# Gated cross-attention with two routed mixture-of-experts feed-forward layers

A Trainium2 kernel in Tile, and a series of changes to it. Each change is traced through the code, then its result is given.

The kernel keeps 2048 token rows in sixteen SBUF tiles `xs` and runs a top-k cross-attention, a 32-way expert layer, a head-wise cross-attention and an 8-expert layer. Between the layers, rows pass through DRAM tiles such as `y_dram`, `slot_dram` and `h4_dram`, from which GpSimd gathers or into which it scatters by index. The middle part is cut into Python generators (`sums4`, `norm4`, `stage3`, `route4`, `plan4` and others), and the string `ORDER` says which generator is advanced next. Engines named in a `manual_schedule` issue their instructions in that traced order, while the remaining engines are placed by Tile's scheduler. Tile adds the semaphore waits, and a tile whose tag has no free slot waits for the last readers of an older tile of that tag.

## The inputs

The reference program's inputs, by name, type and shape:

~~~text
x: float32 [4, 512, 512]
ctx_2048: float32 [4, 64, 512]
itok_Sx4_0_63: int32 [512, 4]
g_xattn: float32 [2]
g_ffn: float32 [2]
L0_xattn_desc_router: float32 [64, 512]
L0_xattn_W_q: float32 [512, 512]
L0_xattn_b_q: float32 [512]
L0_ffn_gate_w: float32 [32, 512]
L0_ffn_bias: float32 [32]
L0_ffn_w_gate: float32 [32, 256, 512]
L0_ffn_w_up: float32 [32, 256, 512]
L0_ffn_w_down: float32 [32, 512, 256]
L0_ffn_sg: float32 [256, 512]
L0_ffn_su: float32 [256, 512]
L0_ffn_sd: float32 [512, 256]
L1_ffn_router_w: float32 [8, 512]
L1_ffn_gate_w: float32 [8, 512, 352]
L1_ffn_up_w: float32 [8, 512, 352]
L1_ffn_down_w: float32 [8, 352, 512]
L1_ffn_s_gate_w: float32 [512, 704]
L1_ffn_s_gate_b: float32 [704]
L1_ffn_s_up_w: float32 [512, 704]
L1_ffn_s_up_b: float32 [704]
L1_ffn_s_down_w: float32 [704, 512]
L1_ffn_s_down_b: float32 [512]
~~~

## The kernel

This version passes the check below. Parts that the changes do not touch are left out, as marked.

~~~python
import math
from contextlib import ExitStack
import concourse.bass as bass
import concourse.tile as tile
from concourse import mybir
from concourse._compat import with_exitstack
from concourse.masks import make_identity
F32 = mybir.dt.float32
I32 = mybir.dt.int32
AF = mybir.ActivationFunctionType
ALU = mybir.AluOpType
AX = mybir.AxisListType
PSUM = bass.MemoryType.PSUM
DRAM = bass.MemoryType.DRAM
P = 128
B, S, D = 4, 512, 512
T = B * S
NT = T // P
TB = S // P
DC = D // P
N = 64
KSET = 4
HEADS = 16
HD = D // HEADS
# ... lines 25 to 27 left out
HC = CAP - P
NT2 = 3 * E0 // 2
NSLOT = E0 * CAP
E1, I1 = 8, 352
NT4 = (2 * T + E1 * (P - 1)) // P
NTS = 2 * T // P + E1 // 2
NCOL4 = E1 * T // P
FETCH = [K0] * 9 + [5, 4, 3, 3, 3, 2, 2]
NROW = 9
ORDER = """
e2 k e2 s e2*2 s*4 e2*2 s*4 e3 s k s e3 s e2 s e2 s*6 n2 e3*2 s*2 e3 s e3 n2*2 t2 s e3 n2*2 s e3 s t2*3 l2 s*8
d2 s*3 d2 l2*2 q s*2 d2 s d2 a0 s d2*2 s*2 a0 a1 s a0 d2*2 s*4 d2 a0*2 d2 s*2 a0 s k a1 s*7 n0*4 s t0*2 n0
t0*2 a1 l0 s l0 s*2 d0 l0 s r0 a1 s*3 d0 a1*2 n3 s r0 d0*2 s*2 d0 n3*3 s r0 n3 s d0 r0 s d0 t3 d0 t3 s*5 n1
t3*2 r0*4 n1 d0 n1*3 l3 t1*4 l3 l1*2 l3 d3 r0 l1 d0 r1 p r1*3 d3*2 r1 d3*3 r1*4 p d3 p*2 w d1 d3 w d1 p d3*2
d1*3 p*2 d1*4 p d1
"""
NYK = 7
NW = 3
WROW = 2 * DC * I1
IS = [2 * P + P // 2, 3 * P]
GROUPS = [[TB * b + g for b in range(B)] for g in range(TB)]
EARLY = 2
PLACE = {t: (g, j) for g, ts in enumerate(GROUPS) for j, t in enumerate(ts)}
EPS = 1e-5
BIG = 3.0e38
SENT = -3.3e38
HIT = 3.3e38
EXP = [1.000000032258689, 0.4999999419164143, 0.16666430800008777, 0.041668004726484326,
       0.008374195651311374, 0.0013843606757282282]
ATANH = [2.0000000079251326, 0.6666631453227477, 0.4002491838338203, 0.2796046659571802,
         0.28179035143824765]
@with_exitstack
def flamingo_gated(
    ctx: ExitStack,
    tc: tile.TileContext,
    x, xT, ctxs, kblk, vblk, itok, g_xattn, g_ffn,
    descT, w_q, b_q,
    gate0T, bias0, wgu0, wd0, wsgu0, wsd0,
    gate1T, wgu1, wd1, wsgu1a, wsgu1b, wsd1, sgb1, sub1, sdb1,
    out,
):
    nc = tc.nc
    V, A, G, PE = nc.vector, nc.scalar, nc.gpsimd, nc.tensor
    const = ctx.enter_context(tc.tile_pool(name="const", bufs=1))
    dram = ctx.enter_context(tc.tile_pool(name="dram", bufs=1, space=DRAM))
    sm = ctx.enter_context(tc.tile_pool(name="sm", bufs=2))
    work = ctx.enter_context(tc.tile_pool(name="work", bufs=2))
    ps_t = ctx.enter_context(tc.tile_pool(name="ps_t", bufs=2, space=PSUM))
    ps = ctx.enter_context(tc.tile_pool(name="ps", bufs=2, space=PSUM))
    h_dram = dram.tile([T, D + E0], F32, name="h_dram")
    y_dram = dram.tile([NSLOT + P, D], F32, name="y_dram")
    cnt_dram = dram.tile([(NT + 1) * E0, P], F32, name="cnt_dram")
    h4_dram = dram.tile([T, D], F32, name="h4_dram")
    slot_dram = dram.tile([E1 * T, 2], F32, name="slot_dram")
    y4_dram = dram.tile([2 * T, D], F32, name="y4_dram")
    xs = [const.tile([P, D], F32, name=f"x{t}") for t in range(NT)]
    lnT = [const.tile([P, DC, S], F32, name=f"lnT{g}") for g in range(B)]
    descT_sb = const.tile([P, DC, N], F32, name="descT_sb")
    nc.sync.dma_start(out=descT_sb, in_=descT)
    wq_sb = []
    for ec in range(DC):
        wq = work.tile([P, D], F32, name=f"wq{ec}", tag="row", bufs=NROW)
        nc.sync.dma_start(out=wq, in_=w_q[ec * P : (ec + 1) * P, :])
        wq_sb.append(wq)
    itok_sb = const.tile([P, TB, KSET], I32, name="itok_sb")
    nc.sync.dma_start(out=itok_sb, in_=itok.rearrange("(s p) k -> p s k", p=P))
    bq_sb = const.tile([P, DC], F32, name="bq_sb")
    nc.sync.dma_start(out=bq_sb, in_=b_q)
    gx = const.tile([P, 2], F32, name="gx")
    nc.sync.dma_start(out=gx, in_=g_xattn.partition_broadcast(P))
    gf = const.tile([P, 2], F32, name="gf")
    nc.sync.dma_start(out=gf, in_=g_ffn.partition_broadcast(P))
    ctx_sb = const.tile([P, B // 2, D], F32, name="ctx_sb")
    gate0_sb = const.tile([P, DC, E0], F32, name="gate0_sb")
    bias0_sb = const.tile([P, E0], F32, name="bias0_sb")
    gate1_sb = const.tile([P, DC, E1], F32, name="gate1_sb")
    for g in range(B):
        if g % 2 == 0:
            for h in range(2):
                nc.sync.dma_start(out=lnT[g + h], in_=xT[g + h])
        for t in GROUPS[g]:
            nc.sync.dma_start(out=xs[t], in_=x[t * P : (t + 1) * P, :])
        if g == 0:
# ... lines 111 to 117 left out
    ident = const.tile([P, P], F32, name="ident")
    make_identity(nc, ident)
    ones = const.tile([P, P], F32, name="ones")
    V.memset(ones, 1.0)
    tri = const.tile([P, P], F32, name="tri")
# ... lines 123 to 126 left out
    inv_n = const.tile([P, P], F32, name="inv_n")
    V.memset(inv_n, 1.0 / N)
    tokid = const.tile([P, NT], I32, name="tokid")
    G.iota(tokid, pattern=[[P, NT]], base=0, channel_multiplier=1)
    tok1 = const.tile([P, NT], F32, name="tok1")
    G.tensor_scalar(tok1, tokid, 1.0, None, ALU.add)
    scope12 = ExitStack()
    sm12 = scope12.enter_context(tc.tile_pool(name="sm12", bufs=1))
    tri1 = sm12.tile([P, P], F32, name="tri1")
    G.tensor_tensor(tri1, tri, ident, ALU.add)
    ident2 = sm12.tile([P, N], F32, name="ident2")
    G.tensor_tensor(ident2, ident[:, :N], ident[:, N:], ALU.add)
    iota_i = sm12.tile([P, N], I32, name="iota_i")
    G.iota(iota_i, pattern=[[1, N]], base=0, channel_multiplier=0)
    iota_f = sm12.tile([P, N], F32, name="iota_f")
    G.tensor_copy(iota_f, iota_i)
    NQ = NT2 // 3
    slot_no = const.tile([P, NQ, 3], F32, name="slot_no")
    for r in range(3):
        G.tensor_scalar(
            slot_no[:, :, r], tok1[:, 0:1].to_broadcast([P, NQ]), -1.0 + (P if r == 1 else 0), None, ALU.add
        )
    G.tensor_scalar(slot_no[HC:, :, 1], slot_no[HC:, :, 1], -float(HC), None, ALU.add)
    odd = const.tile([P, NQ, 3], F32, name="odd")
# ... lines 151 to 153 left out
    expert_i = sm12.tile([P, NQ, 3], I32, name="expert_i")
    G.iota(expert_i, pattern=[[2, NQ], [0, 3]], base=0, channel_multiplier=0)
    expert = const.tile([P, NQ, 3], F32, name="expert")
    G.tensor_copy(expert, expert_i)
    G.tensor_tensor(expert, expert, odd, ALU.add)
    neg4e = const.tile([P, NQ, 3], F32, name="neg4e")
    G.tensor_scalar(neg4e, expert, -float(P // E0), None, ALU.mult)
    zrow_i = sm12.tile([P, NQ, 2], I32, name="zrow_i")
    G.iota(zrow_i, pattern=[[-3 * P, NQ], [-2 * P, 2]], base=NSLOT, channel_multiplier=1)
    zrow = sm12.tile([P, NQ, 2], F32, name="zrow")
    G.tensor_copy(zrow, zrow_i)
    back = sm12.tile([P, NQ, 2], F32, name="back")
    G.memset(back, 0.0)
    G.memset(back[:, :, 1], float(CAP))
    wbuf = [const.tile([P, WROW + 3 * D], F32, name=f"wbuf{w}") for w in range(NW)]
    def rsqrt_near(y, w, a):
        q = w[1]
        V.tensor_scalar(y.bitcast(I32), a.bitcast(I32), -0.5, 1597463007.0, ALU.mult, ALU.add)
        V.tensor_tensor(w[0], y, y, ALU.mult)
        V.tensor_tensor(w[0], w[0], a, ALU.mult)
        V.tensor_scalar(q, w[0], 0.375, -1.25, ALU.mult, ALU.add)
        V.tensor_tensor(q, q, w[0], ALU.mult)
        V.scalar_tensor_tensor(y, q, 1.875, y, ALU.add, ALU.mult)
    def rsqrt(a, n, tag):
        y = sm.tile([P, n], F32, name=f"rs_{tag}", tag=f"rs_{n}")
        w = sm.tile([P, 2, n], F32, name=f"rw_{tag}", tag=f"rw_{n}")
        rsqrt_near(y, (w[:, 0], w[:, 1]), a)
        w = w[:, 0]
        V.tensor_tensor(w, y, y, ALU.mult)
        V.scalar_tensor_tensor(w, w, -0.5, a, ALU.mult, ALU.mult)
        V.scalar_tensor_tensor(y, w, 1.5, y, ALU.add, ALU.mult)
        return y
    def exp_parts(e, c, m, q):
        magic = 12582912.0
        V.tensor_scalar(c, c, -87.0, None, ALU.max)
        V.tensor_scalar(m, c, 1.4426950408889634, magic, ALU.mult, ALU.add)
        V.tensor_scalar(m, m, magic, None, ALU.subtract)
        V.scalar_tensor_tensor(c, m, -0.693359375, c, ALU.mult, ALU.add)
        V.scalar_tensor_tensor(c, m, 2.12194440e-4, c, ALU.mult, ALU.add)
        V.tensor_scalar(q, c, EXP[-1], None, ALU.mult)
        for a in EXP[-2::-1]:
            V.scalar_tensor_tensor(q, q, a, c, ALU.add, ALU.mult)
        V.tensor_scalar(c.bitcast(I32), m, 127.0, 8388608.0, ALU.add, ALU.mult)
        V.scalar_tensor_tensor(e, q, 1.0, c, ALU.add, ALU.mult)
    def exp_neg(e, a, n, tag):
        m = sm.tile([P, n], F32, name=f"em_{tag}", tag=f"em_{tag}")
        q = sm.tile([P, n], F32, name=f"eq_{tag}", tag=f"eq_{tag}")
        exp_parts(e, a, m, q)
    def transposed(dst, src, name, part=slice(0, P)):
        pt = ps_t.tile([P, DC, P], F32, name=name, tag="pt")
        for c in range(DC):
            PE.transpose(pt[:, c, :], src[:, c * P : (c + 1) * P], ident)
        A.copy(dst, pt[:, :, part])
    def top_picks(s, k, width, v8, rep, mr):
        n = s.shape[1]
        for j in range(n):
            V.max(out=v8[:, j, :], in_=s[:, j, :width])
        V.tensor_copy(rep[:, :, :k], v8[:, :, :k])
        for j in range(n):
            V.match_replace(
                out=mr[:, j, :], in_to_replace=rep[:, j, :], in_values=s[:, j, :], imm_value=HIT
            )
    before = ExitStack()
    ENG = mybir.EngineType
    before.enter_context(tc.manual_schedule(engines={ENG.PE, ENG.DVE, ENG.Activation}))
    inv_sqrt_d = 1.0 / math.sqrt(D)
    NP = 2 * TB
    def tiles2(p):
        return [GROUPS[2 * p + a][k] for k in range(B) for a in range(2)]
    zero = work.tile([P, D], F32, name="zero", tag="row", bufs=NROW)
    G.memset(zero, 0.0)
    full = sm12.tile([E0, P], F32, name="full")
    G.memset(full, float(4 * T))
    nc.sync.dma_start(out=cnt_dram[NT * E0 :, :], in_=full)
    nc.sync.dma_start(out=y_dram[NSLOT:, :], in_=zero)
    nc.sync.dma_start(out=slot_dram.rearrange("(c p) k -> c (p k)", p=P), in_=zero[:, : 2 * P])
    chain = sm12.tile([P, 7, NP * E0], F32, name="chain")
    flat = chain.rearrange("p a n -> p (a n)")
    itok_f = sm12.tile([P, TB, KSET], F32, name="itok_f")
    V.tensor_copy(itok_f, itok_sb)
    mask, bm = chain[:, 0, :].rearrange("p (g n) -> p g n", n=N), sm12.tile([P, TB, N], F32, name="bm")
    for g in range(TB):
        V.tensor_scalar(mask[:, g, :], iota_f, itok_f[:, g, 0:1], None, ALU.is_equal)
        for k in range(1, KSET):
            V.scalar_tensor_tensor(
                mask[:, g, :], iota_f, itok_f[:, g, k : k + 1], mask[:, g, :], ALU.is_equal, ALU.max
            )
    V.tensor_scalar(bm, mask, 1.0, BIG, ALU.subtract, ALU.mult)
    pm = ps.tile([P, D], F32, name="pm", tag="g")
    for ec in range(2):
# ... lines 244 to 248 left out
    pb = ps.tile([1, N], F32, name="pb", tag="u")
# ... lines 250 to 253 left out
    msum = sm12.tile([P, 1], F32, name="msum")
    mrow = work.tile([P, D], F32, name="mrow", tag="sg")
# ... lines 256 to 258 left out
    bq_desc = sm12.tile([1, N], F32, name="bq_desc")
    V.tensor_copy(bq_desc, pb)
    pmt = ps.tile([P, DC + 1, N], F32, name="pmt", tag="u")
# ... lines 262 to 264 left out
    mT = sm12.tile([P, DC, N], F32, name="mT")
    A.copy(mT, pmt[:, :DC, :])
    V.scalar_tensor_tensor(
        mask, pmt[:, None, DC, :].to_broadcast([P, TB, N]), inv_sqrt_d, mask, ALU.mult, ALU.mult
    )
    V.tensor_tensor(bm, bm, mask, ALU.add)
    s1 = sm12.tile([P, NP, N + 6], F32, name="s1")
    G.memset(s1[:, :, N:], SENT)
    v1, rep1 = [sm12.tile([P, NP, 8], F32, name=n) for n in ("v1", "rep1")]
    G.memset(rep1, SENT)
    PARTS = [[0], [1], [2, 3]]
    stats1, scores1, wa1, gates1 = {}, {}, {}, {}
    def tiles1(u):
        return [t for g in PARTS[u] for t in GROUPS[g]]
    def look1(u):
        n = len(tiles1(u))
        s6 = sm12.tile([P, n, 6], F32, name=f"s61_{u}", tag="s61")
        mv = stats1[u] = sm12.tile([P, n, 2], F32, name=f"mv1_{u}", tag=f"mv1_{u}")
        for j, t in enumerate(tiles1(u)):
            V.bn_stats(s6[:, j, :], xs[t])
            V.bn_aggr(mv[:, j, :], s6[:, j, :])
    def score1(p):
        pss = ps.tile([P, S], F32, name=f"pss{p}", tag="g")
# ... lines 288 to 293 left out
        sT = work.tile([P, S], F32, name=f"sT{p}", tag="sg")
        A.copy(sT, pss)
        scores1[p] = ps_t.tile([P, B, 2 * N], F32, name=f"pst{p}", tag="pt")
        for k in range(B):
            PE.transpose(scores1[p][:, k, :], sT[:, k * P : (k + 1) * P], ident)
    def pick1(u):
        na = len(PARTS[u])
        n = B * na
        a = sm12.tile([P, 5, n], F32, name=f"a1_{u}", tag="a1", bufs=2)
# ... lines 303 to 323 left out
        wa = wa1[u] = sm12.tile([P, n, N], F32, name=f"wa{u}", tag=f"wa{n}")
# ... lines 325 to 328 left out
    norms2 = [sm12.tile([P, 5, NP], F32, name=f"n2_{p}") for p in range(2)]
    def mix1(u):
# ... lines 331 to 333 left out
        pw = ps_t.tile([P, na, 2, P], F32, name=f"pw{u}", tag="pt")
# ... lines 335 to 338 left out
        wT = work.tile([P, 2, 2, P], F32, name=f"wT{u}", tag="xnT", bufs=3)
        A.copy(wT[:, :na], pw)
        def sums(kk, a):
            for r in range(2):
                k = 2 * kk + r
                j, i = B * a + k, 2 * k + off + a
                t = tiles1(u)[j]
                po = ps.tile([P, D], F32, name=f"po1_{t}", tag="ou"[(kk * na + a) % 2])
                h = slice(r * N, (r + 1) * N)
                PE.matmul(po, lhsT=wT[h, a, kk, :], rhs=ctx_sb[h, kk, :], start=True, stop=True)
                V.scalar_tensor_tensor(
                    xs[t], po, gates1[u][:, j : j + 1], xs[t], ALU.mult, ALU.add, accum_out=a5[:, 4, i : i + 1]
                )
        def means(c):
            V.tensor_scalar(a5[:, 0, c], a5[:, 4, c], -1.0 / D, None, ALU.mult)
        def squares(i):
            t = tiles2(p)[i]
            sq = work.tile([P, S], F32, name=f"sq{t}", tag="sg")
            A.activation(sq, xs[t], AF.Square, bias=a5[:, 0, i : i + 1], accum_out=a5[:, 1, i : i + 1])
# ... lines 358 to 366 left out
    def cols(t):
        g, j = PLACE[t]
        return lnT[g][:, :, j * P : (j + 1) * P]
    def norm2(p):
        nm, ss, va, nb, _ = [norms2[p][:, j, :] for j in range(5)]
        V.tensor_scalar(va, ss, 1.0 / D, EPS, ALU.mult, ALU.add)
        rs = rsqrt(va, NP, f"b{p}")
        V.tensor_tensor(nb, nm, rs, ALU.mult)
        norms2[p] = rs, nb
    def turn2(p):
        rs, nb = norms2[p]
        for j, t in enumerate(tiles2(p)):
            h = work.tile([P, D], F32, name=f"h{t}", tag="row", bufs=NROW)
            V.tensor_scalar(h, xs[t], rs[:, j : j + 1], nb[:, j : j + 1], ALU.mult, ALU.add)
            nc.sync.dma_start(out=h_dram[t * P : (t + 1) * P, :D], in_=h)
            transposed(cols(t), h, f"pth{t}")
    lgs = {}
    def logits2(p):
        pl = ps.tile([P, S], F32, name=f"pl{p}", tag="u")
# ... lines 386 to 391 left out
        lT = work.tile([P, S], F32, name=f"lT{p}", tag="sg")
        A.copy(lT[: 2 * E0, :], pl[: 2 * E0, :])
        plt = ps_t.tile([P, B, 2 * E0], F32, name=f"plt{p}", tag="pt")
        for k in range(B):
            PE.transpose(plt[:, k, :], lT[: 2 * E0, k * P : (k + 1) * P], ident[: 2 * E0, : 2 * E0])
        lgs[p] = sm12.tile([P, NP * E0], F32, name=f"lg{p}", tag="lg", bufs=2)
        A.copy(lgs[p], plt.rearrange("p k e -> p (k e)"))
    s2 = sm12.tile([P, NP, E0 + 2], F32, name="s2")
    G.memset(s2[:, :, E0:], SENT)
    v2, rep2 = [sm12.tile([P, NP, 8], F32, name=n) for n in ("v2", "rep2")]
    G.memset(rep2, SENT)
    sel2 = sm12.tile([P, B, TB, E0], F32, name="sel2")
    rows2 = sm12.tile([P, B, TB, E0], F32, name="rows2")
    G.memset(rows2[:, :, 0, :], 0.0)
    def gate2(p):
# ... lines 407 to 442 left out
        r = sm12.tile([P, NP], F32, name=f"r2_{p}", tag="r2")
# ... lines 444 to 446 left out
        wts = sm12.tile([P, B, 2, E0], F32, name=f"wts{p}", tag="wts")
# ... lines 448 to 453 left out
    def load_w0(w, wgu_d, wd_d):
        wgu = wbuf[w % NW][:, : 2 * DC * I0].rearrange("p (c i) -> p c i", c=DC)
        wd = wbuf[w % NW][:, 2 * DC * I0 :][:, : I0 // P * D].rearrange("p (c d) -> p c d", d=D)
        nc.sync.dma_start(out=wgu, in_=wgu_d)
        nc.sync.dma_start(out=wd, in_=wd_d)
        return wgu, wd
    lim = const.tile([P, 2], F32, name="lim")
# ... lines 461 to 464 left out
    def shared0(g, wgu, wd, early):
        it = work.tile([P, I0 // P, S], F32, name=f"it0s_{g}", tag="it")
        for ic in range(I0 // P):
            pg = ps.tile([P, S], F32, name=f"pg0s_{g}_{ic}", tag="g")
            pu = ps.tile([P, S], F32, name=f"pu0s_{g}_{ic}", tag="u")
# ... lines 470 to 477 left out
            sg = work.tile([P, 512], F32, name=f"sg0s_{g}_{ic}", tag="sg")
# ... lines 479 to 487 left out
        for j, t in enumerate(GROUPS[g]):
            po = ps.tile([P, D], F32, name=f"po0s_{t}", tag="o")
# ... lines 490 to 501 left out
    def run(steps):
        for _ in steps:
            pass
# ... lines 505 to 540 left out
    upto = sm12.tile([P, B + 1, E0], F32, name="upto")
    G.memset(upto[:, 0, :], 0.0)
    row_sum = sm12.tile([P, B, E0], F32, name="row_sum")
# ... lines 544 to 547 left out
    ptot = ps.tile([P, NT, E0], F32, name="ptot", tag="g")
# ... lines 549 to 552 left out
    pcnt = ps.tile([P, B, P], F32, name="pcnt", tag="u")
# ... lines 554 to 556 left out
    counts = work.tile([P, B, P], F32, name="counts", tag="row", bufs=NROW)
    A.copy(counts, pcnt)
    nc.sync.dma_start(out=cnt_dram[: NT * E0, :].rearrange("(k p) t -> p k t", p=P), in_=counts)
    ppos = ps.tile([P, NT, E0], F32, name="ppos", tag="o")
# ... lines 561 to 563 left out
    in_tile = sm12.tile([P, 2, E0], F32, name="in_tile")
# ... lines 565 to 567 left out
    lookf = sm12.tile([P, NQ, 3], F32, name="lookf")
# ... lines 569 to 572 left out
    look2 = const.tile([P, NT2], I32, name="look2")
    V.tensor_copy(look2, lookf.rearrange("p q r -> p (q r)"))
    tok2 = const.tile([P, NT2], F32, name="tok2")
# ... lines 576 to 580 left out
    get2 = const.tile([P, NT2], I32, name="get2")
    rows_of = const.tile([P, NT, 8], I32, name="rows_of")
    key2, kept2 = [
        chain[:, j : j + 2, :].rearrange("p a n -> p (a n)").rearrange("p (t e) -> p t e", e=E0) for j in (2, 4)
    ]
    back_, zrow_ = [
        v.rearrange("p q s -> p (q s)")[:, None, :].to_broadcast([P, NT, E0]) for v in (back, zrow)
    ]
    V.scalar_tensor_tensor(key2, ppos, float(P), back_, ALU.is_ge, ALU.mult)
    V.tensor_tensor(key2, key2, ppos, ALU.subtract)
    V.scalar_tensor_tensor(
        kept2, ppos, float(CAP), sel2.rearrange("p k j e -> p (k j) e"), ALU.is_lt, ALU.mult
# ... lines 593 to 597 left out
    by_hand = ExitStack()
    by_hand.enter_context(tc.manual_schedule(engines={ENG.PE, ENG.DVE}))
    loop = ExitStack()
    loop.enter_context(tc.manual_schedule(engines={ENG.Pool, ENG.SP}))
    def views4(w):
        wgu = wbuf[w % NW][:, :WROW].rearrange("p (a c i) -> p a c i", a=2, c=DC)
        return wgu, wbuf[w % NW][:, WROW:].rearrange("p (c d) -> p c d", d=D)
    chunks = [(0, P), (P, P), (2 * P, I1 - 2 * P)]
    def views_s4(u, w):
        gu, d = wbuf[w % NW][:, : 2 * DC * IS[u]], wbuf[w % NW][:, 2 * DC * IS[u] :]
        return gu.rearrange("p (a c i) -> p a c i", a=2, c=DC), d[:, : (3 - u) * D].rearrange("p (c d) -> p c d", d=D)
    def load_shared4(u, w):
        wgu, wd = views_s4(u, w)
        nc.sync.dma_start(out=wgu, in_=(wsgu1a, wsgu1b)[u])
        nc.sync.dma_start(out=wd[:, 0:2, :], in_=wsd1[u * IS[0] :, :][: 2 * P, :].rearrange("(c p) d -> p c d", p=P))
        if u == 0:
            for h in range(2):
                nc.sync.dma_start(out=wd[h * N : (h + 1) * N, 2, :], in_=wsd1[2 * P : IS[0], :])
    W4 = 2 + E0
    W5 = W4 + 1 + NTS
    weights, rows0, xbTs, sgs, its = {}, {}, {}, {}, {}
    def parts0(i):
        q, r = divmod(i, 3)
        if r == 1:
            return [(slice(0, HC), 2 * q), (slice(HC, P), 2 * q + 1)]
        return [(slice(0, P), 2 * q + r // 2)]
    def weights0(i):
        for _, e in parts0(i):
            if e not in weights:
                weights[e] = load_w0(1 + e, wgu0[e], wd0[e])
    FIND = [range(0, 2), range(2, 4)] + [range(i, i + 4) for i in range(4, NT2, 4)]
    found = {}
    def find0(k):
        found[k] = work.tile([P, 4, P], F32, name=f"found{k}", tag="xn")
# ... lines 632 to 641 left out
    def count0(k):
        c, n, f = slice(FIND[k][0], FIND[k][-1] + 1), len(FIND[k]), found.pop(k)
        V.tensor_tensor(f[:, :n], f[:, :n], slots2[:, c, None].to_broadcast([P, n, P]), ALU.is_le)
        tok = tok2[:, c]
        ct = sm.tile([P, 4], F32, name=f"ct{k}", tag="ct")
        V.tensor_reduce(ct[:, :n], f[:, :n], AX.X, ALU.add)
        V.tensor_tensor(tok, tok, ct[:, :n], ALU.add)
        V.tensor_scalar(get2[:, c], tok, float(T - 1), None, ALU.min)
    def get0(i):
        rows0[i] = work.tile([P, D + E0], F32, name=f"xb{i}", tag="row", bufs=NROW)
        G.indirect_dma_start(
            out=rows0[i],
            out_offset=None,
            in_=h_dram[:, :],
            in_offset=bass.IndirectOffsetOnAxis(ap=get2[:, i : i + 1], axis=0),
            bounds_check=T - 1,
            oob_is_err=False,
        )
    def in0(i):
        xbTs[i] = work.tile([P, DC, P], F32, name=f"xbT{i}", tag="xnT", bufs=3)
        transposed(xbTs[i], rows0[i], f"ptb{i}")
    def up0(i):
        xbT, xb = xbTs.pop(i), rows0.pop(i)
        gu = ps.tile([P, 2 * I0], F32, name=f"gu{i}", tag="g")
# ... lines 666 to 671 left out
        sg = work.tile([P, 512], F32, name=f"sgb{i}", tag="sg")
# ... lines 673 to 678 left out
    def turn0(i):
        pt = ps.tile([P, I0 // P, P], F32, name=f"ptj{i}", tag="u")
        sg = sgs.pop(i)
        for ic in range(I0 // P):
            PE.transpose(pt[:, ic, :], sg[:, ic * P : (ic + 1) * P], ident)
        its[i] = work.tile([P, I0 // P, P], F32, name=f"itb{i}", tag="it")
        A.copy(its[i], pt)
    def down0(i):
        it = its.pop(i)
        po = ps.tile([P, D], F32, name=f"pob{i}", tag="o")
# ... lines 689 to 694 left out
        y = work.tile([P, D], F32, name=f"y{i}", tag="row", bufs=NROW)
        V.tensor_copy(y, po)
        return y
    def mean3(b):
        pmn = ps.tile([P, D], F32, name=f"pmn{b}", tag="o")
        h = slice(b % 2 * N, (b % 2 + 1) * N)
        PE.matmul(pmn, lhsT=inv_n[h, :], rhs=ctx_sb[h, b // 2, :], start=True, stop=True)
        for t in range(b * TB, (b + 1) * TB):
            n = N if t % TB == TB - 1 else P
            V.scalar_tensor_tensor(xs[t][:n, :], pmn[:n, :], gx[:n, 1:2], xs[t][:n, :], ALU.mult, ALU.add)
# ... lines 705 to 715 left out
    k2 = sm12.tile([P, NT, 8], F32, name="k2")
# ... lines 717 to 720 left out
    over = sm12.tile([P, len(some)], F32, name="over")
    for j, t in enumerate(some):
        V.tensor_scalar(over[:, j : j + 1], k2[:, t, FETCH[t] : FETCH[t] + 1], 0.0, None, ALU.is_gt)
    beyond = const.tile([P, 1], I32, name="beyond")
    in0(0)
# ... lines 726 to 728 left out
    for i in range(NT2):
# ... lines 730 to 748 left out
        if i == B:
            pov = ps.tile([P, len(some)], F32, name="pov", tag="o")
            PE.matmul(pov, lhsT=ones, rhs=over, start=True, stop=True)
            n_over = sm12.tile([P, 1], F32, name="n_over")
# ... lines 753 to 757 left out
    c4 = ctx.enter_context(tc.tile_pool(name="c4", bufs=1))
    sm4 = ctx.enter_context(tc.tile_pool(name="sm4", bufs=2))
    scope3 = ExitStack()
    between = scope3.enter_context(tc.tile_pool(name="between", bufs=1))
    TURN = [2, 0, 3, 1]
    FIRST = [6, 2, 14, 10, 3, 11, 15, 7, 0, 4, 8, 12, 5, 1, 9, 13]
    T2 = 2 * TB
    s4, mr4 = [[c4.tile([P, T2, E1 + 6], F32, name=f"{n}_{i}") for i in range(2)] for n in ("s4", "mr4")]
    v84, rep4 = [[c4.tile([P, T2, 8], F32, name=f"{n}_{i}") for i in range(2)] for n in ("v84", "rep4")]
    sel4 = [c4.tile([P, T2, E1], F32, name=f"sel4_{i}") for i in range(2)]
# ... lines 768 to 770 left out
    prior4 = c4.tile([P, NT + 1, E1], F32, name="prior4")
    G.memset(prior4[:, 0, :], 0.0)
    base_i = c4.tile([P, E1], I32, name="base_i")
    G.iota(base_i, pattern=[[-T, E1]], base=E1 * T, channel_multiplier=0)
    base4 = c4.tile([P, E1], F32, name="base4")
    G.tensor_copy(base4, base_i)
    ent = c4.tile([P, NT, 2, 2], F32, name="ent")
    ent_i = c4.tile([P, NT, 2], I32, name="ent_i")
    for i in range(2):
        for k in range(2):
            g, g2 = TURN[2 * i : 2 * i + 2]
            G.iota(
                ent_i[:, i * T2 : (i + 1) * T2, k].rearrange("p (g j) -> p g j", g=2),
                pattern=[[(g2 - g) * P, 2], [TB * P, TB]], base=1 + k * T + g * P, channel_multiplier=1,
            )
    G.tensor_copy(ent[:, :, :, 0], ent_i)
    cmask = c4.tile([P, N], F32, name="cmask")
# ... lines 788 to 792 left out
    gate1p = c4.tile([P, DC, 32], F32, name="gate1p")
    G.memset(gate1p, 0.0)
    G.tensor_copy(gate1p[:, :, :E1], gate1_sb)
    fold = c4.tile([P, E1], F32, name="fold")
# ... lines 797 to 799 left out
    tile_i = c4.tile([P, NT4], I32, name="tile_i")
# ... lines 801 to 805 left out
    stats4 = [c4.tile([P, 3, TB], F32, name=f"st4_{g}") for g in range(B)]
    def look4(t):
        g, j = PLACE[t]
        V.tensor_scalar(stats4[g][:, 1, j : j + 1], stats4[g][:, 0, j : j + 1], -1.0 / D, None, ALU.mult)
        sq = work.tile([P, D], F32, name=f"sq4_{t}", tag="xn")
        A.activation(
            sq, xs[t], AF.Square, bias=stats4[g][:, 1, j : j + 1], accum_out=stats4[g][:, 2, j : j + 1]
        )
    def fetch(t, k):
        yk = between.tile([P, D], F32, name=f"yk{t}_{k}", tag="yk", bufs=NYK)
        G.indirect_dma_start(
            out=yk,
            out_offset=None,
            in_=y_dram[:, :],
            in_offset=bass.IndirectOffsetOnAxis(ap=rows_of[:, t, k : k + 1], axis=0),
            bounds_check=NSLOT + P - 1,
            oob_is_err=False,
        )
        return yk
    def sums4():
        todo = [(t, k) for t in FIRST for k in range(FETCH[t])]
        coming = [fetch(*todo[n]) for n in range(NYK)]
        for n, (t, k) in enumerate(todo):
            g, j = PLACE[t]
            if k < FETCH[t] - 1:
                V.tensor_tensor(xs[t], xs[t], coming.pop(0), ALU.add)
            else:
                V.scalar_tensor_tensor(
                    xs[t], xs[t], 1.0, coming.pop(0), ALU.mult, ALU.add, accum_out=stats4[g][:, 0, j : j + 1]
                )
                look4(t)
            if n + NYK < len(todo):
                coming.append(fetch(*todo[n + NYK]))
            yield
    def scales4(g, tag):
        a = sm4.tile([P, 2, TB], F32, name=f"va4_{tag}", tag="va4", bufs=3)
        V.tensor_scalar(a[:, 0, :], stats4[g][:, 2, :], 1.0 / D, EPS, ALU.mult, ALU.add)
        rs = rsqrt(a[:, 0, :], TB, f"ln4_{tag}")
        V.tensor_tensor(a[:, 1, :], stats4[g][:, 1, :], rs, ALU.mult)
        return rs, a[:, 1, :]
    rows4n = {}
    def norm4(g):
        rs, nb = scales4(g, f"d{g}")
        for j, t in enumerate(GROUPS[g]):
            yield
            rows4n[t] = work.tile([P, D], F32, name=f"xn4_{t}", tag="row", bufs=NROW)
            A.activation(rows4n[t], xs[t], AF.Identity, bias=nb[:, j : j + 1], scale=rs[:, j : j + 1])
            nc.sync.dma_start(out=h4_dram[t * P : (t + 1) * P, :], in_=rows4n[t])
        yield
    def turn_in4(g):
        for t in GROUPS[g]:
            transposed(cols(t), rows4n.pop(t), f"pt4_{t}")
            yield
    def logits4(g):
        pl = ps.tile([P, S], F32, name=f"pl4_{g}", tag="u")
        for c in range(DC):
            PE.matmul(pl[32 * c : 32 * c + 32, :], lhsT=gate1p[:, c, :], rhs=lnT[g][:, c, :], start=True, stop=True)
        lT = work.tile([P, S], F32, name=f"lT4_{g}", tag="xn")
        A.copy(lT, pl)
        yield
        pl = ps_t.tile([P, TB, E1], F32, name=f"plt4_{g}", tag="pt")
        for j in range(TB):
            PE.matmul(pl[:, j, :], lhsT=lT[:, j * P : (j + 1) * P], rhs=fold, start=True, stop=True)
        def take():
            i, h = divmod(TURN.index(g), 2)
            h = slice(h * TB, (h + 1) * TB)
            s, v8, rep, mr, sel = [v[i][:, h] for v in (s4, v84, rep4, mr4, sel4)]
            V.tensor_copy(s[:, :, :E1], pl)
            for j in range(TB):
                V.max(out=v8[:, j, :], in_=s[:, j, :E1])
            V.tensor_copy(rep[:, :, :2], v8[:, :, :2])
            for j in range(TB):
                V.match_replace(out=mr[:, j, :], in_to_replace=rep[:, j, :], in_values=s[:, j, :], imm_value=HIT)
            V.tensor_scalar(sel, mr[:, :, :E1], HIT, None, ALU.is_equal)
            n = TURN.index(g) * TB
            for j in range(TB):
                V.tensor_tensor(prior4[:, n + j + 1, :], prior4[:, n + j, :], sel[:, j, :], ALU.add)
        yield take
    def places4(i):
        pos = ps.tile([P, T2, E1], F32, name=f"pos4_{i}", tag="u")
        PE.matmul(pos, lhsT=tri, rhs=sel4[i], start=True, stop=False)
        PE.matmul(pos, lhsT=ones, rhs=prior4[:, i * T2 : (i + 1) * T2, :], start=False, stop=True)
        return pos
    def route4(i):
# ... lines 890 to 892 left out
        key = sm4.tile([P, T2, E1], F32, name=f"key4_{i}", tag="key4", bufs=1)
# ... lines 894 to 897 left out
        k8 = sm4.tile([P, T2, 8], F32, name=f"k84_{i}", tag="k84", bufs=1)
        for j in range(T2):
            V.max(out=k8[:, j, :], in_=key[:, j, :])
        slot = sm4.tile([P, T2, 2], I32, name=f"slot4_{i}", tag="slot4")
        V.tensor_scalar(slot, k8[:, :, 0:2], -1.0, float(E1 * T), ALU.mult, ALU.add)
        yield
        p = sm4.tile([P, T2, E1], F32, name=f"p4_{i}", tag="p4", bufs=1)
        a = sm4.tile([P, T2, E1], F32, name=f"a4_{i}", tag="a4", bufs=1)
        V.tensor_tensor(a, s[:, :, :E1], v8[:, :, 0:1].to_broadcast([P, T2, E1]), ALU.subtract)
        exp_neg(p.rearrange("p t e -> p (t e)"), a.rearrange("p t e -> p (t e)"), T2 * E1, "d")
        yield
        V.tensor_tensor(p, p, sel, ALU.mult)
        r = sm4.tile([P, T2], F32, name=f"r4_{i}", tag="r4")
        V.tensor_reduce(r, p, AX.X, ALU.add)
        V.reciprocal(r, r)
        V.tensor_scalar(r, r, gf[:, 1:2], None, ALU.mult)
        V.tensor_tensor(p, p, r[:, :, None].to_broadcast([P, T2, E1]), ALU.mult)
        yield
        for k in range(2):
            V.tensor_tensor(a, key, k8[:, :, k : k + 1].to_broadcast([P, T2, E1]), ALU.is_equal)
            V.tensor_tensor(a, a, p, ALU.mult)
            V.tensor_reduce(ent[:, i * T2 : (i + 1) * T2, k, 1], a, AX.X, ALU.add)
        yield
        for n in range(T2):
            for k in range(2):
                d = G.indirect_dma_start(
                    out=slot_dram[:, :],
                    out_offset=bass.IndirectOffsetOnAxis(ap=slot[:, n, k : k + 1], axis=0),
                    in_=ent[:, i * T2 + n, k, :],
# ... lines 927 to 934 left out
    gb_sb = c4.tile([P, 2, 3], F32, name="gb_sb")
    ub_sb = c4.tile([P, 2, 3], F32, name="ub_sb")
    nc.sync.dma_start(out=gb_sb, in_=sgb1)
    nc.sync.dma_start(out=ub_sb, in_=sub1)
    def keys3(b):
        kb = between.tile([P, DC, 4, N], F32, name=f"kb{b}", tag="kb", bufs=2)
        vb = between.tile([P, HEADS // 2, 2, HD], F32, name=f"vb{b}", tag="vb", bufs=2)
        nc.sync.dma_start(out=kb, in_=kblk[b])
        nc.sync.dma_start(out=vb, in_=vblk[b])
        return kb, vb
    pairs3 = [(2 * pair, 2 * pair + 1) for pair in range(2)]
    kv3 = {}
    loop.close()
    by_hand.close()
    with tc.If(nc.values_load(beyond[0:1, :], min_val=0, max_val=P * NT) > 0):
        for t in some:
            for k in range(FETCH[t], K0):
                V.tensor_tensor(xs[t], xs[t], fetch(t, k), ALU.add)
    by_hand.enter_context(tc.manual_schedule(engines={ENG.PE, ENG.DVE}))
    cneg = c4.tile([P, N], F32, name="cneg")
    V.tensor_scalar(cneg, cmask, 1.0, 10000.0, ALU.subtract, ALU.mult)
    inv_sqrt_hd = 1.0 / math.sqrt(HD)
    queries = []
    def query3():
        rs, nb = scales4(B - 1, "q")
        for j, t in enumerate(GROUPS[B - 1]):
            q = work.tile([P, D], F32, name=f"q{t}", tag="row", bufs=NROW)
            A.activation(q, xs[t], AF.Identity, bias=nb[:, j : j + 1], scale=rs[:, j : j + 1])
            queries.append(q)
    def stage3(pair):
        bs = pairs3[pair]
        last = GROUPS[B - 1][2 * pair : 2 * pair + 2]
        qs = queries[2 * pair : 2 * pair + 2]
        qT2 = work.tile([P, 2, DC, N], F32, name=f"qT{pair}", tag="xnT", bufs=3)
# ... lines 969 to 971 left out
        yield
        at_, aT_ = [lnT[1 + 2 * pair][:, c : c + 2, :] for c in (0, 2)]
        at = at_.rearrange("p c (h k) -> p (c h) k", k=N)
        aT = aT_.rearrange("p c (r m) -> p (c r) m", m=P)
        pqs = []
        kbs, vbs = zip(*[kv3[b] for b in bs])
        for half in range(2):
            pq = ps.tile([P, 8, N], F32, name=f"pq{pair}_{half}", tag="gu"[half])
# ... lines 980 to 994 left out
        mx = sm.tile([P, HEADS], F32, name=f"mx{pair}", tag="mx")
# ... lines 996 to 1003 left out
        for half in range(2):
            pt = ps_t.tile([P, 4, P], F32, name=f"pta{pair}_{half}", tag="pt")
# ... lines 1006 to 1010 left out
        for j, b in enumerate(bs):
            pa = ps.tile([P, D], F32, name=f"pa{b}", tag="o")
# ... lines 1013 to 1027 left out
    def shared4(u, w, g, wd2=None):
        wgu, wd = views_s4(u, w)
        it = work.tile([P, 3, S], F32, name=f"it1_{u}_{g}", tag="it")
        for ic in range(3):
            pg = ps.tile([P, S], F32, name=f"pg1_{u}_{g}_{ic}", tag="g")
            pu = ps.tile([P, S], F32, name=f"pu1_{u}_{g}_{ic}", tag="u")
# ... lines 1034 to 1045 left out
            sg = work.tile([P, S], F32, name=f"sg1_{u}_{g}_{ic}", tag="sg")
# ... lines 1047 to 1051 left out
        for j in range(TB // 2):
            two = (j, j + TB // 2)
            pos = [ps.tile([P, D], F32, name=f"po1_{u}_{g}_{k}", tag="o") for k in two]
# ... lines 1055 to 1071 left out
    def gather(out_, src, idx, n):
        G.indirect_dma_start(
            out=out_,
            out_offset=None,
            in_=src[:, :],
            in_offset=bass.IndirectOffsetOnAxis(ap=idx, axis=0),
            bounds_check=n - 1,
            oob_is_err=False,
        )
    at4 = [W4 + 1 + i if i < NTS else W5 + 1 + (i - NTS) % 2 for i in range(NT4)]
    wrow, gat4, put4 = [c4.tile([P, NT4], I32, name=n) for n in ("wrow", "gat4", "put4")]
    used = c4.tile([P, 1], I32, name="used")
    slots = c4.tile([P, 2, NT4], F32, name="slots")
    def weights4(i):
        wgu, wd = views4(at4[i])
        gather(wgu.rearrange("p a c i -> p (a c i)"), wgu1, wrow[:, i : i + 1], E1 * P)
        gather(wd.rearrange("p c d -> p (c d)"), wd1, wrow[:, i : i + 1], E1 * P)
    def plan4():
        total4 = ps.tile([P, E1], F32, name="total4", tag="o")
        PE.matmul(total4, lhsT=ones, rhs=prior4[:, NT, :], start=True, stop=True)
        yield
        plan = c4.tile([P, 2, E1], F32, name="plan")
        magic = 12582912.0
        ntl, first = plan[:, 0, :], plan[:, 1, :]
        V.tensor_scalar(ntl, total4, 1.0 / P, 0.5 - 1.0 / (2 * P), ALU.mult, ALU.add)
        V.tensor_scalar(ntl, ntl, magic, magic, ALU.add, ALU.subtract)
        V.memset(first, 0.0)
        for e in range(1, E1):
            V.tensor_tensor(first[:, e : e + 1], first[:, e - 1 : e], ntl[:, e - 1 : e], ALU.add)
        yield
        eid, same, tile_f, tile_c = [c4.tile([P, NT4], F32, name=n) for n in ("eid", "same", "tile_f", "tile_c")]
        V.tensor_copy(tile_f, tile_i)
        V.tensor_copy(tile_c, tile_i)
        part_f = c4.tile([P, 1], F32, name="part_f")
# ... lines 1106 to 1110 left out
        used_f = c4.tile([P, 1], F32, name="used_f")
        V.tensor_tensor(used_f, first[:, E1 - 1 :], ntl[:, E1 - 1 :], ALU.add)
        V.tensor_copy(used, used_f)
        V.memset(same, 0.0)
        V.tensor_tensor(same[:, NW:NTS], eid[:, NW:NTS], eid[:, : NTS - NW], ALU.is_equal)
        V.tensor_scalar(eid, eid, float(P), part_f, ALU.mult, ALU.add)
        V.scalar_tensor_tensor(wrow, same, float(4 * E1 * P), eid, ALU.mult, ALU.add)
        yield
        V.tensor_scalar(ntl, ntl, -1.0, float(T // P), ALU.mult, ALU.add)
        column, more = tile_f, c4.tile([P, NT4], F32, name="more")
# ... lines 1121 to 1123 left out
        pick4 = c4.tile([P, NT4], F32, name="pick4")
        V.tensor_scalar(pick4, column, part_f, None, ALU.is_equal)
        yield
        tab4 = c4.tile([P, P, 2], F32, name="tab4")
        nc.sync.dma_start(out=tab4, in_=slot_dram.rearrange("(c p) k -> c p k", p=P))
        pslot = ps.tile([P, 2, NT4], F32, name="pslot", tag="u")
        for k in range(2):
            PE.matmul(pslot[:, k, :], lhsT=tab4[:, :, k], rhs=pick4, start=True, stop=True)
        yield
        V.tensor_copy(slots, pslot)
        gatf, putf = column, pick4
        V.tensor_scalar(gatf, slots[:, 0, :], 1.0, 1.0, ALU.max, ALU.subtract)
        V.tensor_scalar(putf, gatf, float(T), -float(T), ALU.is_ge, ALU.mult)
        V.tensor_tensor(gat4, gatf, putf, ALU.add)
        yield
        V.tensor_scalar(putf, slots[:, 0, :], 0.0, float(4 * T), ALU.is_equal, ALU.mult)
        V.scalar_tensor_tensor(put4, slots[:, 0, :], -1.0, putf, ALU.add, ALU.add)
        yield
    queue = ExitStack()
    queue.enter_context(tc.manual_schedule(engines={ENG.Pool, ENG.Activation, ENG.SP}))
    def logs(g):
        lg = logits4(g)
        next(lg)
        yield
        take = next(lg)
        yield
        take()
        yield
    def loads():
        load_shared4(0, W4)
        yield
        for bs in pairs3:
            kv3.update({b: keys3(b) for b in bs})
            yield
    def first_weights():
        for i in range(NW - 1):
            weights4(i)
            yield
    def query():
        query3()
        yield
    does = {"s": sums4(), "p": plan4(), "k": loads(), "w": first_weights(), "q": query()}
    for g in range(B):
        does |= {f"d{g}": shared4(0, W4, g), f"n{g}": norm4(g), f"t{g}": turn_in4(g), f"l{g}": logs(g)}
    for i in range(2):
        does |= {f"a{i}": stage3(i), f"r{i}": route4(i), f"e{i + 2}": shared0(i + 2, *ws0, False)}
    for what in ORDER.split():
        what, _, n = what.partition("*")
        for _ in range(int(n or 1)):
            next(does[what])
    for steps in does.values():
        assert next(steps, None) is None
    queue.close()
    scope3.close()
    d4 = ctx.enter_context(tc.tile_pool(name="d4", bufs=1))
    wd2 = d4.tile([P, D], F32, name="wd2")
    nc.sync.dma_start(out=wd2, in_=wsd1[IS[0] + 2 * P :, :])
    half_db = d4.tile([P, D], F32, name="half_db")
    nc.sync.dma_start(out=half_db, in_=sdb1.partition_broadcast(P))
# ... lines 1183 to 1185 left out
    def rows4(i):
        xrs[i] = work.tile([P, D], F32, name=f"xr{i}", tag="row", bufs=NROW)
        gather(xrs[i], h4_dram, gat4[:, i : i + 1], T)
    def in4(i):
        xrTs[i] = work.tile([P, DC, P], F32, name=f"xrT{i}", tag="xnT", bufs=3)
        x32 = work.tile([P, DC, B4, 32], F32, name=f"x32_{i}", tag="row", bufs=NROW)
        A.copy(x32, xrs.pop(i).rearrange("p (r c d) -> p c r d", r=B4, c=DC))
        transposed(xrTs[i], x32.rearrange("p c r d -> p (c r d)"), f"ptr{i}")
    def pair_rows4(i):
        rp = d4.tile([P, 2, D], F32, name=f"rp{i}", tag="rp", bufs=3)
        for j in range(2):
            gather(rp[:, j, :], h4_dram, gat4[:, i + j : i + j + 1], T)
        q = d4.tile([P, 2, B4, P], F32, name=f"q{i}", tag="q", bufs=2)
# ... lines 1199 to 1205 left out
    def in4_blocks(i):
        xrTs[i] = work.tile([P, DC, P], F32, name=f"xrT{i}", tag="xnT", bufs=3)
        V.transpose(
            out=xrTs[i].rearrange("p c (a t) -> p a c t", a=B4),
            in_=xqs.pop(i).rearrange("p a (c t) -> p a c t", t=32),
        )
    def up4(i):
        (wgu, _), xbT = views4(at4[i]), xrTs.pop(i)
        pg = ps.tile([P, I1], F32, name=f"pgr{i}", tag="g")
        pu = ps.tile([P, I1], F32, name=f"pur{i}", tag="u")
        for a, p_ in enumerate((pg, pu)):
            for c in range(DC):
                PE.matmul(p_, lhsT=xbT[:, c, :], rhs=wgu[:, a, c, :], start=(c == 0), stop=(c == DC - 1))
        sg = work.tile([P, 512], F32, name=f"sgr{i}", tag="sg")
        A.activation(sg[:, :I1], pg, AF.Silu)
        V.scalar_tensor_tensor(sg[:, :I1], pu, slots[:, 1, i : i + 1], sg[:, :I1], ALU.mult, ALU.mult)
        sgs[i] = sg
    def turn4(i, tag="it"):
        pt = ps_t.tile([P, 3, P], F32, name=f"pti{i}", tag="pt")
        it = work.tile([P, 3, P], F32, name=f"itr{i}", tag=tag)
        sg = sgs.pop(i)
        for ic, (i0, ni) in enumerate(chunks):
            PE.transpose(pt[:ni, ic, :], sg[:, i0 : i0 + ni], ident)
        A.copy(it[:, 0:2, :], pt[:, 0:2, :])
        A.copy(it[: I1 - 2 * P, 2, :], pt[: I1 - 2 * P, 2, :])
        its[i] = it
    def down4(i):
        (_, wd), it = views4(at4[i]), its.pop(i)
        po = ps.tile([P, D], F32, name=f"por{i}", tag="o")
        for ic, (i0, ni) in enumerate(chunks):
            PE.matmul(po, lhsT=it[:ni, ic, :], rhs=wd[:ni, ic, :], start=(ic == 0), stop=(ic == 2))
        yr = work.tile([P, D], F32, name=f"yr{i}", tag="row", bufs=NROW)
# ... lines 1238 to 1249 left out
    BYPE = 4
# ... lines 1251 to 1290 left out
    for t in [t for ts in GROUPS for t in ts]:
        for k in range(2):
            yr = work.tile([P, D], F32, name=f"y4_{t}_{k}", tag="row", bufs=NROW)
# ... lines 1294 to 1299 left out
    def k_major(w):
        w = np.asarray(w)
        *lead, k, m = w.shape
        w = w.reshape(*lead, k // P, P, m)
        return np.ascontiguousarray(np.moveaxis(w, -3, -2))
    def by_32(w):
        w = np.asarray(w)
        *lead, k, m = w.shape
        w = w.reshape(*lead, P // 32, k // P, 32, m)
        return np.ascontiguousarray(np.moveaxis(w, -3, -2).reshape(*lead, P, k // P, m))
    def t(w):
        return np.swapaxes(np.asarray(w), -1, -2)
    def beside(g, u):
        return np.concatenate([t(g), t(u)], axis=-1)
    def by_chunk(v):
        v = np.asarray(v)
        v = np.concatenate([v[: IS[0]], v[IS[0] - P // 2 :]])
        return np.ascontiguousarray(v.reshape(2, 3, P).transpose(2, 0, 1))
    def shared1(part):
        return np.stack([k_major(np.asarray(i[f"L1_ffn_s_{n}_w"])[:, part]) for n in ("gate", "up")], axis=1)
# ... lines 1320 to 1361 left out
def kernel(**inputs):
# ... lines 1363 to 1366 left out
    for name, a in _host_layout(inputs).items():
        arrays[f"in_{name}_dram"] = a
        args.append(
            nc.dram_tensor(f"in_{name}_dram", a.shape, mybir.dt.from_np(a.dtype), kind="ExternalInput").ap()
        )
    args.append(nc.dram_tensor("out_0_dram", (T, D), F32, kind="ExternalOutput").ap())
# ... lines 1373 to 1377 left out
~~~

## The check

Each version is built for the chip and then run in the instruction-level simulator with its race detector on. The run must end, and the outputs must be finite and agree with the reference within bounds. A version can fail by a data race (a PSUM bank conflict among them), a semaphore race, a deadlock, NaN or inf, wrong values, a read of memory that it has not written, or a refusal by the build. The simulator fills memory that was never written with NaN and refuses most reads of bytes that still belong to an earlier tile. Tile gives a tile its slot at its first write; tiles of one tag take their slots in the order in which the code first writes them, while other ready work may be reordered; a deadlock over slots is found when the kernel is built.

## Change 1, to the kernel above

~~~diff
--- before.py
+++ after.py
@@ -35,10 +35,10 @@
 FETCH = [K0] * 9 + [5, 4, 3, 3, 3, 2, 2]
 NROW = 9
 ORDER = """
-e2 k e2 s e2*2 s*4 e2*2 s*4 e3 s k s e3 s e2 s e2 s*6 n2 e3*2 s*2 e3 s e3 n2*2 t2 s e3 n2*2 s e3 s t2*3 l2 s*8
-d2 s*3 d2 l2*2 q s*2 d2 s d2 a0 s d2*2 s*2 a0 a1 s a0 d2*2 s*4 d2 a0*2 d2 s*2 a0 s k a1 s*7 n0*4 s t0*2 n0
+e2 k e2 s e2*2 s*4 e2*2 s*4 e3 s k s e3 s e2 s e2 s*4 e3*2 s*2 n2 s*2 e3 s e3 n2*2 t2 s e3 n2*2 s e3 s t2*3 l2
+s*8 d2 s*3 d2 l2*2 q s*2 d2 s d2 a0 s d2*2 s*2 a0 a1 s a0 d2*2 s*4 d2 a0*2 d2 s*2 a0 s k a1 s*7 n0*4 s t0*2 n0
 t0*2 a1 l0 s l0 s*2 d0 l0 s r0 a1 s*3 d0 a1*2 n3 s r0 d0*2 s*2 d0 n3*3 s r0 n3 s d0 r0 s d0 t3 d0 t3 s*5 n1
-t3*2 r0*4 n1 d0 n1*3 l3 t1*4 l3 l1*2 l3 d3 r0 l1 d0 r1 p r1*3 d3*2 r1 d3*3 r1*4 p d3 p*2 w d1 d3 w d1 p d3*2
+t3*2 r0*4 n1 d0 n1*3 l3 t1*4 l3 l1*2 l3 d3 r0 l1 d0 r1 p r1*3 d3*2 r1 d3*3 r1*4 p d3 p*4 w d1 d3 w d1 d3*2
 d1*3 p*2 d1*4 p d1
 """
 NYK = 7
@@ -1125,7 +1125,8 @@
         V.tensor_scalar(pick4, column, part_f, None, ALU.is_equal)
         yield
         tab4 = c4.tile([P, P, 2], F32, name="tab4")
-        nc.sync.dma_start(out=tab4, in_=slot_dram.rearrange("(c p) k -> c p k", p=P))
+        G.dma_start(out=tab4, in_=slot_dram.rearrange("(c p) k -> c p k", p=P))
+        yield
         pslot = ps.tile([P, 2, NT4], F32, name="pslot", tag="u")
         for k in range(2):
             PE.matmul(pslot[:, k, :], lhsT=tab4[:, :, k], rhs=pick4, start=True, stop=True)
@@ -1140,7 +1141,7 @@
         V.scalar_tensor_tensor(put4, slots[:, 0, :], -1.0, putf, ALU.add, ALU.add)
         yield
     queue = ExitStack()
-    queue.enter_context(tc.manual_schedule(engines={ENG.Pool, ENG.Activation, ENG.SP}))
+    queue.enter_context(tc.manual_schedule(engines={ENG.Pool, ENG.Activation}))
     def logs(g):
         lg = logits4(g)
         next(lg)
~~~

The change reorders `ORDER`, moves the `tab4` load from the SP queue to the Pool queue with an extra yield in `plan4`, and removes SP from the engines that `queue` schedules by hand. Two things are to be checked: whether `tab4` reads `slot_dram` only after every `route4` scatter has landed, and whether the SP transfers can be placed without blocking the hand-ordered Pool and Activation queues.

`route4` scatters with `out=slot_dram[:, :]` on Pool, and `tab4` loads the whole of `slot_dram`. `ORDER` keeps its nine `r0` and nine `r1`, and every `p` but the first stands after the closing `r1*4`. Four printed yields precede the `tab4` line, so the second `p` cannot reach it. Pool issues the load behind the scatters, and as both name one DRAM tile, Tile makes it wait on their semaphores. The Trainium skill ("DMA: Bandwidth & Descriptors") says a full count means the data has landed. The added `yield` is matched: `p` goes from eight to nine. The moved `n2` still has nineteen `s` ahead of it.

On SP remain the transfers of `load_shared4`, `keys3` and `norm4`. Outside the hand order, Tile's scheduler may place another ready transfer ahead of one that waits. Each `norm4` store waits on the `A.activation` traced just before it. `kb` and `vb` have `bufs=2`, so the second pair waits on `stage3(0)`; all six `a0` stand before the third `k`, and its consumer, the second `a1`, stands after. No hand-ordered queue waits on a transfer that waits on that queue's later work.

Verdict: it passes the check.

Result: the version passed the check.

## Change 2, on top of change 1

~~~diff
--- before.py
+++ after.py
@@ -606,13 +606,13 @@
     def views_s4(u, w):
         gu, d = wbuf[w % NW][:, : 2 * DC * IS[u]], wbuf[w % NW][:, 2 * DC * IS[u] :]
         return gu.rearrange("p (a c i) -> p a c i", a=2, c=DC), d[:, : (3 - u) * D].rearrange("p (c d) -> p c d", d=D)
-    def load_shared4(u, w):
+    def load_shared4(u, w, q=nc.sync):
         wgu, wd = views_s4(u, w)
-        nc.sync.dma_start(out=wgu, in_=(wsgu1a, wsgu1b)[u])
-        nc.sync.dma_start(out=wd[:, 0:2, :], in_=wsd1[u * IS[0] :, :][: 2 * P, :].rearrange("(c p) d -> p c d", p=P))
+        q.dma_start(out=wgu, in_=(wsgu1a, wsgu1b)[u])
+        q.dma_start(out=wd[:, 0:2, :], in_=wsd1[u * IS[0] :, :][: 2 * P, :].rearrange("(c p) d -> p c d", p=P))
         if u == 0:
             for h in range(2):
-                nc.sync.dma_start(out=wd[h * N : (h + 1) * N, 2, :], in_=wsd1[2 * P : IS[0], :])
+                q.dma_start(out=wd[h * N : (h + 1) * N, 2, :], in_=wsd1[2 * P : IS[0], :])
     W4 = 2 + E0
     W5 = W4 + 1 + NTS
     weights, rows0, xbTs, sgs, its = {}, {}, {}, {}, {}
@@ -1141,7 +1141,7 @@
         V.scalar_tensor_tensor(put4, slots[:, 0, :], -1.0, putf, ALU.add, ALU.add)
         yield
     queue = ExitStack()
-    queue.enter_context(tc.manual_schedule(engines={ENG.Pool, ENG.Activation}))
+    queue.enter_context(tc.manual_schedule(engines={ENG.Pool, ENG.Activation, ENG.SP}))
     def logs(g):
         lg = logits4(g)
         next(lg)
~~~

The change gives `load_shared4` a queue argument `q` that defaults to `nc.sync`, and puts SP back among the engines that `queue` schedules by hand. Two things are to be checked: whether each `load_shared4` call still issues the same transfers on the same queue, and whether every SP transfer, taken in the order of `ORDER`, waits only on work that needs no later SP transfer.

The new parameter is `q=nc.sync`, and the printed call is `load_shared4(0, W4)`, with two arguments; the diff edits no call. With `u == 0` the body issues `wgu`, `wd[:, 0:2, :]` and the two 64-partition halves of `wd` plane 2. These are the four transfers of the version it starts from, in the same order and on SP.

`tab4` is loaded by `G.dma_start`, so in traced order SP carries those four, then two `kb` and two `vb` for the first pair, four `n2` stores, four loads for the second pair, then twelve stores for `n0`, `n3` and `n1`. The first pair takes unused slots of `bufs=2`. The second pair needs the reads of `stage3(0)`, whose six `a0` are traced before the third `k`; that stage uses the first pair's loads and two of the four `query3` rows. Each store needs its own `A.activation`, and four `n2` rows with four query rows make eight of `NROW = 9`. Every SP wait is on work that stands ahead of it and needs no later SP transfer.

Verdict: it passes the check.

Result: the version passed the check.

## Change 3, on top of change 1

~~~diff
--- before.py
+++ after.py
@@ -939,8 +939,8 @@
     def keys3(b):
         kb = between.tile([P, DC, 4, N], F32, name=f"kb{b}", tag="kb", bufs=2)
         vb = between.tile([P, HEADS // 2, 2, HD], F32, name=f"vb{b}", tag="vb", bufs=2)
-        nc.sync.dma_start(out=kb, in_=kblk[b])
-        nc.sync.dma_start(out=vb, in_=vblk[b])
+        A.dma_start(out=kb, in_=kblk[b])
+        A.dma_start(out=vb, in_=vblk[b])
         return kb, vb
     pairs3 = [(2 * pair, 2 * pair + 1) for pair in range(2)]
     kv3 = {}
@@ -1141,7 +1141,7 @@
         V.scalar_tensor_tensor(put4, slots[:, 0, :], -1.0, putf, ALU.add, ALU.add)
         yield
     queue = ExitStack()
-    queue.enter_context(tc.manual_schedule(engines={ENG.Pool, ENG.Activation}))
+    queue.enter_context(tc.manual_schedule(engines={ENG.Pool, ENG.Activation, ENG.SP}))
     def logs(g):
         lg = logits4(g)
         next(lg)
~~~

The change moves the `kb` and `vb` loads in `keys3` from the SP queue to the Activation queue and puts SP back among the engines that `queue` schedules by hand. Two things are to be checked: whether the second pair's loads wait only on `stage3(0)` reads that need no later Activation instruction, and whether the remaining SP transfers can all complete in their traced order.

`keys3` allocates `kb` and `vb` with `bufs=2`, and each pair loads two of each, so the first pair takes free slots. The second pair is the third `k`. Before it `ORDER` spends `a0` as one, one, one, two and one: all six. The Activation, PE and DVE work of `stage3(0)` is therefore traced ahead of the new loads, and those engines follow the traced order. The last reads of the old `kb` and `vb` depend on nothing behind the loads. The second `a1`, which unpacks `kv3` for the second pair, comes after them. The Trainium skill ("DMA: Bandwidth & Descriptors") lists plain copies as HWDGE work for SP or ACT, so the queue suits them.

SP keeps the four `load_shared4` transfers and the sixteen `h4_dram` stores, since `tab4` is on Pool. A store waits on the `A.activation` written on the line above it. At most four such rows stand between `norm4` and `turn_in4`, within `NROW = 9`. Each SP transfer thus waits on earlier traced work, and the hand order drains.

Verdict: it passes the check.

Result: the version passed the check.

## Change 4, on top of change 1

~~~diff
--- before.py
+++ after.py
@@ -102,9 +102,6 @@
     bias0_sb = const.tile([P, E0], F32, name="bias0_sb")
     gate1_sb = const.tile([P, DC, E1], F32, name="gate1_sb")
     for g in range(B):
-        if g % 2 == 0:
-            for h in range(2):
-                nc.sync.dma_start(out=lnT[g + h], in_=xT[g + h])
         for t in GROUPS[g]:
             nc.sync.dma_start(out=xs[t], in_=x[t * P : (t + 1) * P, :])
         if g == 0:
@@ -232,12 +229,15 @@
     itok_f = sm12.tile([P, TB, KSET], F32, name="itok_f")
     V.tensor_copy(itok_f, itok_sb)
     mask, bm = chain[:, 0, :].rearrange("p (g n) -> p g n", n=N), sm12.tile([P, TB, N], F32, name="bm")
-    for g in range(TB):
-        V.tensor_scalar(mask[:, g, :], iota_f, itok_f[:, g, 0:1], None, ALU.is_equal)
-        for k in range(1, KSET):
-            V.scalar_tensor_tensor(
-                mask[:, g, :], iota_f, itok_f[:, g, k : k + 1], mask[:, g, :], ALU.is_equal, ALU.max
-            )
+    hit = chain[:, 1:5, :].rearrange("p a n -> p (a n)").rearrange("p (k g n) -> p k g n", k=KSET, n=N)
+    for k in range(KSET):
+        G.tensor_tensor(
+            hit[:, k], iota_f[:, None, :].to_broadcast([P, TB, N]),
+            itok_f[:, :, k : k + 1].to_broadcast([P, TB, N]), ALU.subtract,
+        )
+    G.tensor_tensor(hit[:, 0:2], hit[:, 0:2], hit[:, 2:4], ALU.mult)
+    G.tensor_tensor(mask, hit[:, 0], hit[:, 1], ALU.mult)
+    V.tensor_scalar(mask, mask, 0.0, None, ALU.is_equal)
     V.tensor_scalar(bm, mask, 1.0, BIG, ALU.subtract, ALU.mult)
     pm = ps.tile([P, D], F32, name="pm", tag="g")
     for ec in range(2):
@@ -1141,7 +1141,7 @@
         V.scalar_tensor_tensor(put4, slots[:, 0, :], -1.0, putf, ALU.add, ALU.add)
         yield
     queue = ExitStack()
-    queue.enter_context(tc.manual_schedule(engines={ENG.Pool, ENG.Activation}))
+    queue.enter_context(tc.manual_schedule(engines={ENG.Pool, ENG.Activation, ENG.SP}))
     def logs(g):
         lg = logits4(g)
         next(lg)
~~~

The change deletes the loads of `xT` into `lnT`, builds `mask` on GpSimd from products of differences held in `hit`, and returns SP to `queue`'s engines. Two things are to be checked: whether every part of `lnT` is written before its first reader, `score1` included, and whether `hit`, laid over planes of `chain`, yields zero exactly where one of the `itok_f` entries matches.

The deleted line `nc.sync.dma_start(out=lnT[g + h], in_=xT[g + h])` ran for `g` 0 and 2 and `h` 0 and 1, filling all four `lnT` tiles. The next printed writer is `transposed(cols(t), h, f"pth{t}")` in `turn2`. Its `h` is made from `xs[t]` after `mix1` has added `po`, scaled by `gates1[u]`, to it. `mix1` works on the weights that `pick1` prepares from the scores of `score1`. The matmuls of `score1` into `pss` are left out, but `turn2` later overwrites every column of `lnT`, so the deleted loads can have served only readers ahead of it, and the scores need the transposed tokens that `lnT` held. The first remaining write thus lies downstream of the first read, and no issue order can bring it ahead. The diff adds no other writer.

`hit` takes planes 1 to 4 of `chain`, 4 x 256 = 1024 floats, equal to `KSET` x `TB` x `N`; `mask` is plane 0, so they do not overlap. The differences are integers, and the product of four is zero exactly when one is zero, so `is_equal` with 0.0 gives the old mask. That place holds.

`score1` therefore reads `lnT[0]` before anything has been stored there; on a chip it would multiply leftover SBUF bytes.

Verdict: it reads memory that it has not written, or goes out of bounds.

Result: the version read memory that it had not written, or went out of bounds.

~~~text
RuntimeError: Attempt to read data for sbuf tensor lnT0_94 (id: 22) accessed memory that's uninitialized
~~~
